# A change to a kernel

A Trainium2 kernel in raw Bass. Each change is traced through the code before it is run; then its result is given, and at the end why.

## The inputs

The reference program's inputs, by name, type and shape:

~~~text
x: float32 [16, 128, 256]
ctx_1024: float32 [16, 128, 256]
mask_Bx1xS2_ik1: int32 [16, 1, 128]
L0_ffn_in_proj_w: float32 [4, 768, 256]
L0_ffn_in_proj_b: float32 [4, 768]
L0_ffn_out_proj_w: float32 [4, 256, 256]
L0_ffn_out_proj_b: float32 [4, 256]
L0_ffn_ln1_w: float32 [4, 256]
L0_ffn_ln1_b: float32 [4, 256]
L0_ffn_lin1_w: float32 [4, 1024, 256]
L0_ffn_lin1_b: float32 [4, 1024]
L0_ffn_lin2_w: float32 [4, 256, 1024]
L0_ffn_lin2_b: float32 [4, 256]
L0_ffn_ln2_w: float32 [4, 256]
L0_ffn_ln2_b: float32 [4, 256]
L0_ffn_gate_w: float32 [4, 256]
L0_ffn_gate_b: float32 [4]
L1_xattn_Wq: float32 [256, 256]
L1_xattn_bq: float32 [256]
L1_xattn_Wk: float32 [256, 256]
L1_xattn_bk: float32 [256]
L1_xattn_Wv: float32 [256, 256]
L1_xattn_bv: float32 [256]
L1_xattn_Wo: float32 [256, 256]
L1_xattn_bo: float32 [256]
L1_ffn_index_b: int32 [512]
L1_ffn_index_t: int32 [512]
L1_ffn_sw1: float32 [128, 256]
L1_ffn_sb1: float32 [128]
L1_ffn_sw2: float32 [128, 256]
L1_ffn_sb2: float32 [128]
L1_ffn_sw3: float32 [256, 128]
L1_ffn_sb3: float32 [256]
L1_ffn_s_ln_g: float32 [128]
L1_ffn_s_ln_b: float32 [128]
L1_ffn_sg_w: float32 [1, 256]
L1_ffn_sg_b: float32 [1]
L1_ffn_eg_w: float32 [8, 256]
L1_ffn_eg_b: float32 [8]
L1_ffn_exp_bias: float32 [8]
L1_ffn_ew1: float32 [8, 128, 256]
L1_ffn_eb1: float32 [8, 128]
L1_ffn_ew2: float32 [8, 128, 256]
L1_ffn_eb2: float32 [8, 128]
L1_ffn_ew3: float32 [8, 256, 128]
L1_ffn_eb3: float32 [8, 256]
L1_ffn_sel_ln_g: float32 [128]
L1_ffn_sel_ln_b: float32 [128]
~~~

## The kernel

This version passes the check below. Parts that the changes do not touch are left out, as marked.

~~~python
import concourse.bass as bass
from concourse import mybir
from contextlib import ExitStack
B, S, D = 16, 128, 256
KC = D // 128
H, HD = 16, 16
E, TOPK = 4, 2
DFF = 1024
FC = DFF // 128
EM, HM, M = 8, 128, 512
MT = M // 128
UNITS = B * TOPK
# ... lines 13 to 21 left out
W_ALL = E * W_EXP
# ... lines 23 to 26 left out
W_CAUS = KC * 4 * D
# ... lines 28 to 33 left out
V_ALL = E * V_EXP
VC_V, VC_O, VC_SG, VC_SB, VC_ALL = 0, 256, 512, 640, 768
# ... lines 36 to 39 left out
WORD = 8
LOOP_C, LOOP_C_END = 4, 12
C_ID, C_ME, C_MO, C_RNK4, C_ID4, C_RNK8, C_M, C_HALF, C_EPS, C_POW = 0, 128, 129, 130, 134, 138, 146, 150, 151, 152
C_NEG = C_POW + WORD
C_PICK = C_NEG + 1
C_ALL = C_PICK + 2
# ... lines 46 to 53 stand in the diff
    if u < UNITS:
        return u // TOPK if u % TOPK == 0 else None
    return u - UNITS + B if u < UNITS + B else None
# ... lines 57 to 62 left out
def causal(n):
    return isinstance(n, int) and n >= UNITS
def encodes(u):
# ... lines 66 to 72 stand in the diff
    ACT = mybir.ActivationFunctionType
    AX = mybir.AxisListType
    ds = bass.ds
    stack = ExitStack()
    with stack:
        def sb(name, shape, dt=f32):
            return stack.enter_context(nc.sbuf_tensor(name, shape, dt))
        ps = stack.enter_context(nc.psum_tensor("ps", [128, 8, 512], f32))
        x = sb("x", [128, B * D])
        w_hi = sb("w_hi", [128, W_ALL], bf16)
# ... lines 83 to 88 stand in the diff
        gate_b = sb("gate_b", [128, E])
        ones = sb("ones", [128, 128])
        gmean = sb("gmean", [128, KC, B])
        gw = sb("gw", [128, KC, E])
        gate_w = sb("gate_w", [128, UNITS])
        chosen = sb("chosen", [128, UNITS], i32)
        words = sb("words", [128, UNITS // WORD], i32)
# ... lines 96 to 98 left out
        qk = sb("qk", [128, 2 * D])
# ... lines 100 to 102 left out
        khm = sb("khm", [128, KC, 2, 128], bf16)
# ... lines 104 to 119 left out
        xh = sb("xh", [128, KC, 128], bf16)
        xl = sb("xl", [128, KC, 128], bf16)
        h = sb("h", [128, DFF])
        hh = sb("hh", [128, FC, 128], bf16)
        hl = sb("hl", [128, FC, 128], bf16)
# ... lines 125 to 134 left out
        neg = pT[0:PIECES, :, :].rearrange("p h q -> p (h q)")
        neg_b = neg.bitcast(bf16).rearrange("p (n t) -> p n t", t=2)
# ... lines 137 to 142 stand in the diff
        wc_raw = pT[:, :, :].rearrange("p h q -> p (h q)")
        stage_b = stage[:, :, :].rearrange("p a w -> p (a w)").bitcast(bf16)
        wc_hi, wc_lo = stage_b[:, 0:W_CAUS], stage_b[:, W_CAUS:2 * W_CAUS]
        vc = stage[:, :, :].rearrange("p a w -> p (a w)")[:, W_CAUS:W_CAUS + VC_ALL]
        tstage = vec[:, R_STAGE:R_STAGE + 2 * TCH].rearrange("p (a w) -> p a w", a=2)
        tvec = vec[:, R_TVEC:R_TVEC + U_ALL]
        acc, fin = x1b, x1
        v2 = (v, qk[:, :].rearrange("p (h k) -> p h k", k=32))
        x1b2 = (h[:, 0:D], x1b[:, :])
        sde = h[:, 768:768 + 2 * HM]
        s12_b, s3_b = vec[:, 0:2 * D].bitcast(bf16), vec[:, V_EXP:V_EXP + D].bitcast(bf16)
        s12_hi, s12_lo = s12_b[:, 0:KC * 2 * HM], s12_b[:, KC * 2 * HM:2 * KC * 2 * HM]
        s3_hi, s3_lo = s3_b[:, 0:D], s3_b[:, D:2 * D]
        s12_raw, s3_raw = vec[:, 2 * V_EXP:2 * V_EXP + KC * 2 * HM], vec[:, 3 * V_EXP:3 * V_EXP + D]
        s12_bias, s3_bias = vec[:, 3 * V_EXP + D:3 * V_EXP + 2 * D], vec[:, V_EXP + D:V_EXP + 2 * D]
        comb = vec[:, R_COMB:R_COMB + MT * 3 * D]
        rows = w_lo[:, W_ALL - 12 * M:].bitcast(f32).rearrange("p (k m) -> p k m", m=M)
        pos, row_tmp, key_row, pick, zeros = rows[:, 0, :], rows[:, 1, :], rows[:, 2, :], rows[:, 3:5, :], rows[:, 5, 0:D]
# ... lines 161 to 165 left out
        (x_in0, x_in1, x_in2, ctx_in00, ctx_in01, ctx_in10, ctx_in11, ctx_in20, ctx_in21, cst_in, kst_in, mask_in, maskt_in,
         w_in0, w_in1, w_in2, w_in3, vec_in, b1_in, gw_in, wc_in, vc_in, tvec_in) = (sem(n) for n in (
             "x_in0", "x_in1", "x_in2", "ctx_in00", "ctx_in01", "ctx_in10", "ctx_in11", "ctx_in20", "ctx_in21", "cst_in",
             "kst_in", "mask_in", "maskt_in", "w_in0", "w_in1", "w_in2", "w_in3", "vec_in", "b1_in", "gw_in", "wc_in", "vc_in", "tvec_in"))
# ... lines 170 to 172 left out
        cst_ready, ones_ready, vones_ready, b1_zero, b1_hi, b1_ready, w_hi_ready, w_lo_ready, wc_hi_ready, wc_ready = (
            sem(n) for n in ("cst_ready", "ones_ready", "vones_ready", "b1_zero", "b1_hi", "b1_ready", "w_hi_ready",
                             "w_lo_ready", "wc_hi_ready", "wc_ready"))
        (a_stats, a_var, a_veps, a_rstd, a_q, a_T, a_hi, a_split, a_s, a_m01, a_neg, a_sm, a_sn, a_max, a_bias,
         a_p, a_pT, a_pTs, a_pv, a_rsum, a_keep, a_x, a_gstats, a_gvar, a_gveps, a_grstd, a_g, a_gm, a_gmean) = (
# ... lines 178 to 183 stand in the diff
            sem("g_" + n) for n in ("prod", "log", "fill", "dve", "exp", "words", "ready"))
        (y_stats, y_var, y_veps, y_rstd, y_ready, yT_psum, yT_hi, yT_ready) = (
# ... lines 186 to 194 left out
        (x1T_psum, x1T_hi, x1T_split, h_a, h_b, hh_a, hh_b, hl_a, hl_b, ff_psum,
         res2, l2_stats, l2_var, l2_veps, l2_rstd, l2_xn, l2_g, y2_ready, x_acc) = (
            sem(n) for n in ("x1T_psum", "x1T_hi", "x1T_split", "h_a", "h_b",
                             "hh_a", "hh_b", "hl_a", "hl_b", "ff_psum", "res2", "l2_stats", "l2_var", "l2_veps",
# ... lines 199 to 231 left out
        ohb = w_hi[:, free:free + MT * EM * 128].rearrange("p (t e k) -> p t e k", t=MT, k=128)
        free += MT * EM * 128
        xm = w_hi[:, free:free + 2 * EM * 2 * KC * 128].rearrange("p (a e c k) -> p a e c k", a=2, e=EM, k=128)
        free += 2 * EM * 2 * KC * 128
        zm = w_hi[:, free:free + 2 * EM * 2 * 128].rearrange("p (a e c k) -> p a e c k", a=2, e=EM, k=128)
# ... lines 237 to 241 left out
        selb = kst[:, K_SEL:K_SEL + 512].rearrange("p (s k) -> p s k", k=128)
        causb = kst[:, K_CS:K_CS + 256].rearrange("p (s k) -> p s k", k=128)
# ... lines 244 to 251 stand in the diff
        ctx_a = ((ctxb[:, 0, :], ctxb[:, 1, :]), (ctxc[:, :], ybo[:, 1, :]), (x1[:, :], x1b[:, :]))
        PAIRS = B // 2
# ... lines 254 to 261 left out
        yca = tuple(t[:, :, :].rearrange("p c k -> p (c k)").bitcast(f32) for t in (hh, hl))
        block = stack.enter_context(nc.Block())
        @block.sync
        def _(sp):
            sp.dma_start(x[:, 0:2 * D], x_d[:, 0:2 * D]).then_inc(x_in0, 16)
            sp.dma_start(cst[:, :], cst_d).then_inc(cst_in, 16)
            sp.dma_start(stage[:, 0, :], w_d[:, 0:QCH]).then_inc(w_in[0], 16)
            sp.dma_start(stage[:, 1, :], w_d[:, QCH:2 * QCH]).then_inc(w_in[1], 16)
            sp.dma_start(x[:, 2 * D:4 * D], x_d[:, 2 * D:4 * D]).then_inc(x_in1, 16)
            sp.dma_start(ctx_a[1][0], ctx_d[:, 2 * D:3 * D]).then_inc(ctx_in[1][0], 16)
            sp.dma_start(ctx_a[1][1], ctx_d[:, 3 * D:4 * D]).then_inc(ctx_in[1][1], 16)
            sp.dma_start(stage[:, 2, :], w_d[:, 2 * QCH:3 * QCH]).then_inc(w_in[2], 16)
            sp.dma_start(x[:, 4 * D:6 * D], x_d[:, 4 * D:6 * D]).then_inc(x_third, 16)
            sp.dma_start(stage[:, 3, :], w_d[:, 3 * QCH:4 * QCH]).then_inc(w_in[3], 16)
            sp.dma_start(ctx_a[2][0], ctx_d[:, 4 * D:5 * D]).then_inc(ctx_in[2][0], 16)
            sp.dma_start(ctx_a[2][1], ctx_d[:, 5 * D:6 * D]).then_inc(ctx_in[2][1], 16)
            sp.dma_start(kraw, kst_d).then_inc(kst_in, 16)
            sp.dma_start(x[:, 6 * D:], x_d[:, 6 * D:]).then_inc(x_in2, 16)
            sp.dma_start(idx_i[:, 0, :], ib_d).then_inc(idx_in, 16)
# ... lines 281 to 286 stand in the diff
            sp.dma_start(s3_bias, sv_d[:, D:2 * D].broadcast_to([128, D])).then_inc(sv_in, 16)
            def bias_rows(e):
                sp.dma_start(vec[:, ds(e * V_EXP + 2 * D, V_EXP - 2 * D)],
                             vec_d[:, ds(e * V_EXP + 2 * D, V_EXP - 2 * D)].broadcast_to([128, V_EXP - 2 * D])).then_inc(vec_in, 16)
            def next_quarter(i, q):
# ... lines 292 to 295 left out
                sp.dma_start(stage[:, q, :], w_d[:, ds((i + 1) * (4 * QCH) + q * QCH, QCH)]).then_inc(w_in[q], 16)
            def next_ctx(i, j):
                sp.wait_ge(a_pv, i * 2 + (j + 1))
                sp.dma_start(ctx_a[i % 3][j], ctx_d[:, ds((i + 3) * (2 * D) + j * D, D)]).then_inc(ctx_in[i % 3][j], 16)
            assert E == PAIRS // 2
# ... lines 301 to 312 left out
            sp.dma_start(wc_raw, wc_d).then_inc(wc_in, 16)
            sp.wait_ge(w_lo_ready, PAIRS * 3)
            sp.wait_ge(w_lo_quarter, PAIRS)
            sp.dma_start(vc, vc_d.broadcast_to([128, VC_ALL])).then_inc(vc_in, 16)
            sp.wait_ge(a_x, B)
            sp.dma_start(ctxc[:, :], ctx_d[:, 0:D]).then_inc(c_ctx, 16)
            def next_weights(c, j):
                sp.wait_ge(tw_lo, c - 1)
                sp.dma_start(tstage[:, j, :], tw_d[:, ds(c * TCH, TCH)]).then_inc(tw_in1 if j else tw_in0, 16)
            def next_context(b):
                sp.wait_ge(yT_psum, b + B)
                sp.dma_start(ctxc[:, :], ctx_d[:, ds(b * D, D)]).then_inc(c_ctx, 16)
            def put_tokens(b):
                sp.wait_ge(s_y, b + A1)
                sp.dma_start(comb_d[ds(b * S, S), 0:D], x[:, ds(b * D, D)]).then_inc(s_comb, 16)
                if not isinstance(b, int) or b < B - 2:
                    sp.dma_start(ytok_d[ds(b * S, S), :], t1[:, :]).then_inc(s_ytok, 16)
            def put_shared(b):
                sp.wait_ge(s_sum, b + A1)
                sp.dma_start(comb_d[ds(b * S, S), D:2 * D], acc[:, :]).then_inc(s_shared, 16)
                sp.dma_start(out[ds(b * S, S), :], fin[:, :]).then_inc(s_out, 16)
# ... lines 334 to 340 left out
            sp.dma_start(tstage[:, 0, :], tw_d[:, 0:TCH]).then_inc(tw_in0, 16)
            sp.dma_start(tstage[:, 1, :], tw_d[:, TCH:2 * TCH]).then_inc(tw_in1, 16)
            sp.dma_start(tvec, tvec_d.broadcast_to([128, U_ALL])).then_inc(tvec_in, 16)
            sp.dma_start(tg[:, :, :], tg_d).then_inc(tg_in, 16)
# ... lines 345 to 356 left out
            for b in (B - 2, B - 1):
                sp.dma_start(ytok_d[b * S:(b + 1) * S, :], zeros).then_inc(d_zeros, 16)
            sp.wait_ge(d_keys, 16 + 16)
            sp.dma_start(key_row, keys_d.broadcast_to([128, M])).then_inc(row_in, 16)
            for b in range(LOOP_C_END, B + 4):
                if served(b - 1):
                    put_tokens(b - 1)
                if b == B:
                    sp.wait_ge(oT_psum, UNITS + B)
                    sp.dma_start(tb, tb_d).then_inc(tb_in, 16)
# ... lines 367 to 377 left out
        def digit(word, k):
            return (word >> (2 * k)) & 3
        @block.tensor
        def _(pe):
            mm = nc.tensor.matmul
# ... lines 383 to 407 left out
            def pair_scores(i):
                n = counts(i)
                for j in range(2):
                    if i > 1:
                        pe.wait_ge(a_p, n[j] - 4)
                    dst = ps[:, 1 + 4 * (i % 2), 128 * j:128 * j + 128]
# ... lines 414 to 497 left out
            def row_of(e):
                return kst[:, ds(e + K_ROW, 1)].broadcast_to([128, 128])
            def projection_qk(k, base, e):
                pe.wait_ge(yT_ready, k + 1)
                for j in range(4):
                    dst = ps[:, 4, 128 * j:128 * j + 128]
# ... lines 504 to 582 left out
            def out_proj(u, base):
                pe.wait_ge(oo_split, u + 1)
                w = w_of(0, wc_hi, wc_lo, W_OUT, D, D) if base is None else w_of(base, w_hi, w_lo, W_OUT, D, D)
# ... lines 586 to 590 left out
            def hidden(u, half, base, e):
                if half == 1:
                    pe.wait_ge(x1T_split, u + 1)
                elif not isinstance(u, int) or u > 0:
                    pe.wait_ge(res2, u)
# ... lines 596 to 612 stand in the diff
                                      lambda j: w_hi[:, ds(base + (W_L2 + (j0 + j) * D), D)],
                                      lambda j: w_lo[:, ds(base + (W_L2 + (j0 + j) * D), D)],
                                      4, first=(half == 1), final=(half == 0))
                if half == 0:
# ... lines 617 to 620 left out
            def sh_first(b):
# ... lines 622 to 624 left out
                split_products(ps[:, 7, 256:256 + 2 * HM], lambda c: xh[:, c, :], lambda c: xl[:, c, :],
# ... lines 626 to 635 left out
            def block(n, slot, ex, kp, next_k=None, fetch=None):
                m, f, g = n + 1, n - 1, n - 2
                causal_n, causal_m = causal(n), causal(m)
                if not isinstance(m, int) or m > 2:
                    pe.wait_ge(hl_b, m - 2)
# ... lines 641 to 701 left out
            def block_c(b, slot, ex=None):
# ... lines 703 to 708 left out
                if more:
# ... lines 710 to 712 left out
                    elif b < 2:
                        pe.wait_ge(hl_b, m - 2)
# ... lines 715 to 751 left out
                    out_proj(n, None)
            pe.wait_ge(g_words, 1)
# ... lines 754 to 760 stand in the diff
                e = digit(words_pe[u // WORD], u % WORD)
                return e * W_EXP, e
            projection_qk(0, *ex_of(0))
            for n in range(-1, UNITS + 1):
                if n == UNITS - 2:
                    pe.wait_ge(wc_ready, 1)
                fetch = n % WORD == WORD - 4 and n // WORD + 1 < UNITS // WORD
                block(n, n % 2, lambda j: ex_of(n + j), prep_of(n + 2), batch_of(n + 2) if n < UNITS else None,
                      (lambda: words_pe.append(word_of(pe, n // WORD + 1))) if fetch else None)
# ... lines 770 to 847 left out
        def _(act):
            A = nc.scalar.activation
            def copy(dst, src):
                return nc.scalar.copy(dst, src)
            act.dma_start(mask_i, mask_d.broadcast_to([PIECES, B * S])).then_inc(mask_in, 16)
            act.dma_start(maskt_i[:, :], maskt_d).then_inc(maskt_in, 16)
            act.dma_start(ctx_a[0][0], ctx_d[:, 0:D]).then_inc(ctx_in[0][0], 16)
            act.dma_start(ctx_a[0][1], ctx_d[:, D:2 * D]).then_inc(ctx_in[0][1], 16)
            act.dma_start(gw[:, :, :], gw_d).then_inc(gw_in, 16)
            act.dma_start(gate_b[:, :], gb_d.broadcast_to([128, E])).then_inc(gw_in, 16)
            act.wait_ge(cst_in, 16)
            copy(identb[:, :], ident)
            def both_evict(i):
                for j in range(2):
                    act.wait_ge(a_T, i * 2 + (j + 1))
                    copy(yca[j], ps[:, 4 * j, :]).then_inc(a_hi, 1)
            def weights_high(i, q):
                act.wait_ge(w_in[q], i * 16 + 16)
                copy(w_hi[:, ds(i * (4 * QCH) + q * QCH, QCH)], stage[:, q, :]).then_inc(w_hi_ready, 1)
# ... lines 867 to 871 left out
            def mask_diagonals(i):
                if i == 0:
                    act.wait_ge(mask_ready, 16)
                for j in range(2):
                    b = i * 2 + j
                    A(diag[j], ident, ACT.Copy, scale=m01[:, b:b + 1]).then_inc(a_split, 1)
            def probs_evict(i):
                act.wait_ge(a_pT, i * 2 + 2)
                copy(h[:, 512:768], ps[:, 2 + 4 * (i % 2), 0:256]).then_inc(a_pTs, 2)
# ... lines 881 to 885 left out
            for i in range(PAIRS):
# ... lines 887 to 897 left out
                if i == 0:
                    act.wait_ge(kst_in, 16)
# ... lines 900 to 906 stand in the diff
            act.wait_ge(yT_psum, 1)
            copy(ycT_hi[:, 0:KC, :], ps[:, 4, 0:D].rearrange("p (c k) -> p c k", k=128)).then_inc(yT_hi, 1)
# ... lines 909 to 911 left out
            copy(wc_hi, wc_raw).then_inc(wc_hi_ready, 1)
            act.wait_ge(g_dve, 2)
            A(gl[:, 2, :], gl[:, 1, :], ACT.Exp).then_inc(g_exp, 1)
            act.wait_ge(sw_in, 32)
            copy(s12_hi, s12_raw).then_inc(sw_hi, 1)
            copy(s3_hi, s3_raw).then_inc(sw_hi, 1)
            def prep(k, n):
                act.wait_ge(yT_psum, k + 1)
                copy(ycT_hi[:, 0:n, :], ps[:, 4, 0:128 * n].rearrange("p (c k) -> p c k", k=128)).then_inc(yT_hi, 1)
# ... lines 921 to 927 left out
            def shift(u):
                act.wait_ge(mT_psum, u + 1)
                copy(mT[:, :], ps[:, 0, 0:64].bitcast(bf16)).then_inc(mT_sb, 1)
            def exps(u):
# ... lines 932 to 934 left out
                for a, done in ((0, pT_a), (1, pT_b)):
                    A(pT[:, 8 * a:8 * a + 8, :].rearrange("p h q -> p (h q)"),
                      ps[:, 2 * a:2 * a + 2, :].rearrange("p g k -> p (g k)"), ACT.Exp, scale=SCALE_H).then_inc(done, 1)
            def o_evict(u):
                act.wait_ge(oT_psum, u + 1)
                copy(oT[:, :, :], ps[:, 5, :].rearrange("p (a q) -> p a q", q=128)).then_inc(oT_sb, 1)
            def oo(u):
                act.wait_ge(oo_psum, u + 1)
                copy(ooh[:, :, :], ps[:, 5, 0:D].rearrange("p (c k) -> p c k", k=128)).then_inc(oo_hi, 1)
            def x1_hi(u):
                act.wait_ge(x1T_psum, u + 1)
# ... lines 946 to 953 stand in the diff
                    exps(n)
                qk_hi(m)
                if attends(n):
                    o_evict(n)
                if encodes(f):
# ... lines 959 to 961 left out
                if encodes(f):
# ... lines 963 to 966 left out
                if encodes(f):
                    relu(f, 0)
            def tw(c, turn, j):
                act.wait_ge(tw_in1 if j else tw_in0, turn * 16)
                copy(w_hi[:, ds(c * TCH, TCH)], tstage[:, j, :]).then_inc(tw_hi, 1)
            def sh_y(b):
                act.wait_ge(s_yT, b + A1)
                copy(xh[:, :, :], ps[:, 6, 0:D].rearrange("p (c k) -> p c k", k=128)).then_inc(s_yhi, 1)
            def sh_e(b):
# ... lines 976 to 978 left out
                A(sde[:, 0:HM], h[:, 0:HM], ACT.Tanh, scale=0.5).then_inc(s_e, 1)
            def sh_zhi(b):
                act.wait_ge(s_zT, b + A1)
                copy(hh[:, 0, :], ps[:, 6, 256:256 + HM]).then_inc(s_zhi, 1)
# ... lines 983 to 1008 left out
            for b in range(1, B):
                c = b - LOOP_C
                block_c(b, (c, c // 2 + 1, c % 2) if 0 <= c < TCHUNKS else None)
                if b == LOOP_C_END:
                    act.wait_ge(tg_in, 16)
                    copy(tg_h[:, :, :], tg[:, :, :]).then_inc(tg_hi, 1)
            sh_zhi(B - 4)
            sh_e(B - 2)
            for c in range(KC):
                act.wait_ge(d_xT, D1 + c)
                copy(xT[:, :, c, :], ps[:, c, :].rearrange("p (t k) -> p t k", k=128)).then_inc(d_xhi, 1)
            sh_y(B - 1)
            act.wait_ge(d_gb, D1)
            A(dg[:, 1, :, :], dg[:, 0, :, :], ACT.Exp, scale=-1.0).then_inc(d_ge, 1)
# ... lines 1023 to 1025 left out
            copy(ohTb, ps[0:EM, 4, :]).then_inc(d_oTs, 1)
            copy(ohT, ps[0:EM, 4, :]).then_inc(d_oTs, 1)
            def choice_half(a):
                act.wait_ge(d_bc, D1 + a)
                copy(ohb[:, 0, 4 * a:4 * a + 4, :], ps[:, 2 + a, :].rearrange("p (e k) -> p e k", k=128)).then_inc(d_ohb, 1)
            def choice(t):
                act.wait_ge(d_bc, D1 + t + 1)
                copy(ohb[:, t, :, :], ps[:, 2:4, :].rearrange("p a (e k) -> p (a e) k", k=128)).then_inc(d_ohb, 1)
            def hidden_exp(t):
# ... lines 1035 to 1038 left out
                A(de[:, HM * (t % 2):HM * (t % 2) + HM], ps[:, t % 2, 0:HM], ACT.Tanh, scale=0.5).then_inc(d_e, 1)
            def z_hi(t):
                act.wait_ge(d_zT, D1 + t)
                copy(zT[:, t % 2, 0, :], ps[:, 4 + t % 2, 0:HM]).then_inc(d_zhi, 1)
# ... lines 1043 to 1045 left out
            A(dsm[:, 4, :], dsm[:, 3, :], ACT.Exp, scale=-1.0).then_inc(d_we, 1)
# ... lines 1047 to 1055 left out
        def _(dve):
            tt, ts, stt, cp = (nc.vector.tensor_tensor, nc.vector.tensor_scalar, nc.vector.scalar_tensor_tensor,
# ... lines 1058 to 1073 left out
            nc.vector.memset(b1hl[:, :], 0.0).then_inc(b1_zero, 1)
# ... lines 1075 to 1092 left out
            def pair_maxima(i):
                dve.wait_ge(a_s, i * 2 + 2)
                nc.vector.tensor_reduce(mx[:, 0:2], ps[:, 1 + 4 * (i % 2), 0:2 * S].rearrange("p (j s) -> p j s", s=S), AX.X,
                                        ALU.max).then_inc(a_max, 2)
                dve.wait_ge(a_max, i * 2 + 2)
                ts(mx[:, 2:4], mx[:, 0:2], -SCALE_A, None, ALU.mult).then_inc(a_bias, 2)
# ... lines 1099 to 1103 left out
            def pair_x(i):
# ... lines 1105 to 1108 left out
                for j in range(2):
                    stt(xb[j], ps[:, 3 + 4 * (i % 2), D * j:D * j + D], mx[:, 8 + j:9 + j], xb[j], ALU.mult, ALU.add).then_inc(a_x, 1)
# ... lines 1111 to 1122 left out
            def gate_centred():
                dve.wait_ge(g_sums, 16)
                for c in range(KC):
                    last = stt(gw[:, c, :], ps[:, 7, 0:E], -1.0 / D, gw[:, c, :], ALU.mult, ALU.add)
                last.then_inc(g_centred, 16)
            def weights_quarter(i):
                dve.wait_ge(w_hi_ready, i * 4 + ORDER.index(OWN) + 1)
                c0 = i * (4 * QCH) + OWN * QCH
                tt(w_lo[:, c0:c0 + QCH], stage[:, OWN, :], w_hi[:, c0:c0 + QCH], ALU.subtract).then_inc(w_lo_quarter, 1)
            dve.wait_ge(maskt_in, 16)
            ts(m01[:, :], maskt_i[:, :], 0.0, None, ALU.not_equal).then_inc(mask_ready, 16)
            dve.wait_ge(x_in0, 16)
            pair_stats(0)
            pair_tokens(0)
            dve.wait_ge(mask_in, 16)
            masked_keys(0, 2 * S)
            masked_keys(2 * S, B * S)
# ... lines 1140 to 1148 stand in the diff
                    pair_x(i - 1)
                if i >= 3:
                    gate_means(i - 3)
                if i > 0:
                    gate_stats(i - 1)
                if i + 2 < PAIRS:
# ... lines 1155 to 1161 stand in the diff
                if i == 3:
                    dve.wait_ge(b1_hi, 1)
                    for c0, width, rows_f in b1f:
# ... lines 1165 to 1171 stand in the diff
                    for slot in range(2):
                        nc.vector.memset(v2[slot][:, :, HD:HD + 1], 1.0).then_inc(vones_ready, 1)
# ... lines 1174 to 1194 left out
            tt(ycT_lo[:, 0:KC, :], ps[:, 4, 0:D].rearrange("p (c k) -> p c k", k=128), ycT_hi[:, 0:KC, :],
               ALU.subtract).then_inc(yT_ready, 1)
# ... lines 1197 to 1204 left out
            stt(be(0), ps[:, 5, 0:B * E].rearrange("p (b e) -> p b e", e=E), 1.0 / S, gb, ALU.mult, ALU.add).then_inc(g_fill, 1)
# ... lines 1206 to 1220 left out
            ts(picks[:, :, 1], gs[:, 3, :], -1.0, float(E), ALU.mult, ALU.add).then_inc(g_ready, 1)
# ... lines 1222 to 1227 left out
            cp(words[:, :], gs[:, 7, 0:UNITS // WORD]).then_inc(g_words, 1)
# ... lines 1229 to 1243 left out
            def y_low(k, n):
                dve.wait_ge(yT_hi, k + 1)
                tt(ycT_lo[:, 0:n, :], ps[:, 4, 0:128 * n].rearrange("p (c k) -> p c k", k=128), ycT_hi[:, 0:n, :],
                   ALU.subtract).then_inc(yT_ready, 1)
            def bias_v(u, slot, bias):
# ... lines 1249 to 1251 left out
                tt(v2[slot][:, :, 0:HD], ps[:, 6, 0:D].rearrange("p (h d) -> p h d", d=HD),
                   bias.rearrange("p (h d) -> p h d", d=HD), ALU.add).then_inc(v_sb, 1)
# ... lines 1254 to 1264 left out
            def shift_split(u):
# ... lines 1266 to 1269 left out
                tt(mtile[:, :, 1, :], many, mtile[:, :, 0, :], ALU.subtract).then_inc(m_split, 1)
# ... lines 1271 to 1277 left out
            def o_low(u):
                dve.wait_ge(oo_hi, u + 1)
                tt(ool[:, :, :], ps[:, 5, 0:D].rearrange("p (c k) -> p c k", k=128), ooh[:, :, :],
                   ALU.subtract).then_inc(oo_split, 1)
# ... lines 1282 to 1293 left out
                normalized(x1[:, :], t1[:, :], 1).then_inc(l1_xn, 1)
            def x1_low(u):
# ... lines 1296 to 1305 stand in the diff
                tt(t2s[slot], ps[:, 7, 0:D], x1b2[slot], ALU.add).then_inc(res2, 1)
            def stats2(u, slot):
# ... lines 1308 to 1314 left out
            def add_expert(u, xb):
                dve.wait_ge(y2_ready, u + 1)
                stt(xb, y2[:, :], gate_w[:, ds(u, 1)], xb, ALU.mult, ALU.add).then_inc(x_acc, 1)
            words_dve = []
            def bias_of(u):
                return vec[:, ds(digit(words_dve[u // WORD], u % WORD) * V_EXP + (V_QKV + 2 * D), D)]
            def at(b):
                return x[:, ds(b * D, D)]
            def x3(u, b, slot):
                dve.wait_ge(proj_psum, u + 1)
                dve.wait_ge(ybo_ready, u + 1)
                tt(at(b), ps[:, 5, 0:D], ybo[:, slot, :], ALU.add).then_inc(res1, 1)
# ... lines 1327 to 1370 left out
            def block(n, slot, bias_m, add_b, ks, kp):
# ... lines 1372 to 1378 left out
                if kp is not None:
                    y_of(at(kp[1]), kp[0], UNITS if isinstance(kp[0], int) and kp[0] >= B else kp[0] * 2)
                qk_low(m)
                if encodes(f):
                    x1_low(f)
                if encodes(g):
# ... lines 1385 to 1388 left out
                if n % WORD == WORD - 3 and n // WORD + 1 < UNITS // WORD:
                    words_dve.append(word_of(dve, n // WORD + 1))
                shift_split(m)
                if attends(n):
                    o_low(n)
                if encodes(n - 3):
# ... lines 1395 to 1410 stand in the diff
                    y_stats_of(at(ks[1]), ks[0])
            def stats_c(b):
                dve.wait_ge(res1, b + (UNITS + 1))
                stats(at(b), 1, b + B, s_stats, s_var)
            def sh_y(b):
# ... lines 1416 to 1421 left out
                normalized(t1[:, :], at(b), 1).then_inc(s_y, 1)
            def sh_low(b):
                dve.wait_ge(s_yhi, b + A1)
                tt(xl[:, :, :], ps[:, 6, 0:D].rearrange("p (c k) -> p c k", k=128), xh[:, :, :],
                   ALU.subtract).then_inc(s_ysplit, 1)
# ... lines 1427 to 1429 left out
            def sh_silu(b):
                dve.wait_ge(s_e, b + A1)
                stt(h[:, 2 * HM:3 * HM], sde[:, 0:HM], 1.0, h[:, 0:HM], ALU.add, ALU.mult).then_inc(s_a, 1)
            def sh_gate(b):
# ... lines 1434 to 1436 left out
                stt(h[:, 3 * HM:4 * HM], h[:, 2 * HM:3 * HM], 0.5, h[:, HM:2 * HM], ALU.mult, ALU.mult).then_inc(s_g, 1)
# ... lines 1438 to 1445 left out
            def sh_zlow(b):
                dve.wait_ge(s_zhi, b + A1)
                tt(hl[:, 0, :], ps[:, 6, 256:256 + HM], hh[:, 0, :], ALU.subtract).then_inc(s_zsplit, 1)
# ... lines 1449 to 1498 left out
            dve.wait_ge(vec_in, 16 * E)
# ... lines 1500 to 1511 left out
            for n in range(-1, UNITS + 1):
                if n == UNITS - 1:
                    dve.wait_ge(vc_in, 16)
                block(n, n % 2, vc[:, VC_V:VC_V + D] if causal(n + 1) else bias_of(n + 1), (n - 4) // 2, stats_of(n + 3),
                      norm_of(n + 2))
# ... lines 1517 to 1522 stand in the diff
                    nc.vector.memset(zeros, 0.0).then_inc(d_zero, 1)
                if b in (LOOP_C_END + 1, LOOP_C_END + 2):
# ... lines 1525 to 1528 left out
                if b == LOOP_C_END:
                    dve.wait_ge(tvec_in, 16)
                    dve.wait_ge(tg_hi, 1)
                    tt(tg_l[:, :, :], tg[:, :, :], tg_h[:, :, :], ALU.subtract).then_inc(tg_split, 1)
            def token_low(c):
                dve.wait_ge(d_xhi, D1 + c)
                tt(xT[:, :, KC + c, :], ps[:, c, :].rearrange("p (t k) -> p t k", k=128), xT[:, :, c, :],
                   ALU.subtract).then_inc(d_xsplit, 1)
# ... lines 1537 to 1573 left out
            tt(dsm[:, 3, :], dg[:, 3, :, 0], dsm[:, 2, :], ALU.subtract).then_inc(d_diff, 1)
# ... lines 1575 to 1604 left out
            def mask_z(t):
                dve.wait_ge(d_zhi, D1 + t)
                tt(zT[:, t % 2, 1, :], ps[:, 4 + t % 2, 0:HM], zT[:, t % 2, 0, :], ALU.subtract).then_inc(d_zsplit, 1)
# ... lines 1608 to 1649 left out
        def _(pool):
# ... lines 1651 to 1706 left out
            tt(s3_lo, s3_raw, s3_hi, ALU.subtract).then_inc(sw_ready, 1)
            def at(b):
                return x[:, ds(b * D, D)]
            def y_root(k):
                rstd(0, k + 1, y_var, y_veps, y_rstd)
            def y_bias(u, k, slot, base):
# ... lines 1713 to 1715 left out
                tt(ybo[:, slot, :], y[:, :], vec[:, ds(base + V_OUT, D)], ALU.add).then_inc(ybo_ready, 1)
            def x_bias(b, slot):
                pool.wait_ge(res1, b + (UNITS - 1))
                pool.wait_ge(x_acc, b * 2 + 2)
                tt(ybo[:, slot, :], at(b), vc[:, VC_O:VC_O + D], ALU.add).then_inc(ybo_ready, 1)
            def affine1(u, base):
                pool.wait_ge(l1_xn, u + 1)
# ... lines 1723 to 1728 stand in the diff
                    pool.wait_ge(res2, u - 1)
                tt(x1b2[slot], x1[:, :], vec[:, ds(base + V_L2, D)], ALU.add).then_inc(x1b_ready, 1)
            def affine2(u, base):
                pool.wait_ge(l2_xn, u + 1)
                tt(y2[:, :], y2[:, :], vec[:, ds(base + V_G2, D)], ALU.mult).then_inc(l2_g, 1)
                pool.wait_ge(l2_g, u + 1)
                tt(y2[:, :], y2[:, :], vec[:, ds(base + V_B2, D)], ALU.add).then_inc(y2_ready, 1)
            def block(n, slot, ex, kp, km):
                m, f = n + 1, n - 1
                if encodes(f):
# ... lines 1739 to 1743 left out
                else:
                    y_bias(m, km, 1 - slot, ex(1))
# ... lines 1746 to 1754 stand in the diff
            def sh_affine(b):
                pool.wait_ge(s_gn, b + A1)
                if not isinstance(b, int) or b > 0:
                    pool.wait_ge(s_zT, b + (A1 - 1))
                tt(h[:, 512:512 + HM], h[:, 640:640 + HM], vc[:, VC_SG:VC_SG + HM], ALU.mult).then_inc(s_gg, 1)
                pool.wait_ge(s_gg, b + A1)
                tt(h[:, 512:512 + HM], h[:, 512:512 + HM], vc[:, VC_SB:VC_SB + HM], ALU.add).then_inc(s_z, 1)
            def sh_sum(b):
                pool.wait_ge(s_sh, b + A1)
                pool.wait_ge(s_out, b * 16 + 16)
                tt(fin[:, :], acc[:, :], at(b), ALU.add).then_inc(s_sum, 1)
# ... lines 1766 to 1792 left out
            pool.wait_ge(vec_in, 16 * E)
            pool.wait_ge(vc_in, 16)
            pool.wait_ge(g_words, 1)
# ... lines 1796 to 1801 stand in the diff
                    words_pool.append(word_of(pool, n // WORD + 1))
            y_root(B + 3)
            def gather(tiles, c0, c1, rows_d, done):
                for t in tiles:
                    nc.gpsimd.indirect_dma_start(out=comb[:, t * 3 * D + c0:t * 3 * D + c1], out_offset=None,
                                                 in_=rows_d[:, :],
                                                 in_offset=bass.IndirectOffsetOnAxis(ap=gidx[:, t:t + 1], axis=0)
# ... lines 1809 to 1870 left out
    return c, k, np.arange(M, dtype=np.float32)[None, :]
def _chunks(np, w):
    n = w.shape[0] // 128
    return np.concatenate([w[128 * c:128 * (c + 1)] for c in range(n)], axis=1)
def kernel(**inputs):
    import numpy as np
    import concourse.bacc as bacc
    from concourse.bass_utils import run_bass_kernel_spmd
    a = {k: np.asarray(v) for k, v in inputs.items()}
    f0 = {k[7:]: v for k, v in a.items() if k.startswith("L0_ffn_")}
    at = {k[9:]: v for k, v in a.items() if k.startswith("L1_xattn_")}
    f1 = {k[7:]: v for k, v in a.items() if k.startswith("L1_ffn_")}
    tokens = lambda t: np.ascontiguousarray(t.transpose(1, 0, 2).reshape(S, B * D))
    cat = np.concatenate
    w = cat([cat([_chunks(np, f0["in_proj_w"][e].T), _chunks(np, f0["out_proj_w"][e].T),
                  _chunks(np, f0["lin1_w"][e].T), _chunks(np, f0["lin2_w"][e].T)], axis=1) for e in range(E)], axis=1)
    wc = cat([_chunks(np, cat([at["Wq"], at["Wk"], at["Wv"]]).T), _chunks(np, at["Wo"].T)], axis=1)
# ... lines 1888 to 1895 stand in the diff
    tw = cat([_chunks(np, e12),
              cat([f1["ew3"][e].T for e in range(EM)], axis=1)], axis=1)
    tvec = cat([f1["sel_ln_g"], f1["sel_ln_b"],
                f1["sg_b"], f1["eg_b"], f1["exp_bias"]])[None, :]
    tg = cat([f1["sg_w"], f1["eg_w"]]).T.reshape(KC, 128, EM + 1).transpose(1, 0, 2)
    tb = cat([f1["eb1"], f1["eb2"], f1["eb3"]], axis=1)
    cst, kst, pos = _consts(np)
# ... lines 1903 to 1909 stand in the diff
        "cst": cst, "kst": kst, "pos": pos,
    }
    arrays = {f"in_{k}": np.ascontiguousarray(v) for k, v in arrays.items()}
    nc = bacc.Bacc("TRN2", target_bir_lowering=False, num_devices=1)
    args = [nc.dram_tensor(k, v.shape, mybir.dt.from_np(v.dtype), kind="ExternalInput").ap() for k, v in arrays.items()]
    out = nc.dram_tensor("out", (B * S, D), mybir.dt.float32, kind="ExternalOutput").ap()
    comb = nc.dram_tensor("comb", (B * S, 2 * D), mybir.dt.float32, kind="Internal").ap()
    ytok = nc.dram_tensor("ytok", (B * S, D), mybir.dt.float32, kind="Internal").ap()
    keys = nc.dram_tensor("keys", (1, M), mybir.dt.float32, kind="Internal").ap()
    encoder_kernel(nc, *args, out, comb, ytok, keys)
    r = run_bass_kernel_spmd(nc, [arrays], core_ids=[0])
    return np.asarray(r.results[0]["out"]).reshape(B, S, D)
~~~

## The check

Each version is built for the chip and then run in the instruction-level simulator with its race detector on. The run must end, and the outputs must be finite and agree with the reference within bounds. A version can fail by a data race, a semaphore race, a deadlock, NaN or inf, wrong values, a read of memory that it has not written, or a refusal by the build. The simulator fills memory that was never written with NaN and refuses most reads of bytes that still belong to an earlier tile.

## Change 1, to the kernel above

~~~diff
--- before.py
+++ after.py
@@ -46,8 +46,10 @@
 K_SEL, K_CS, K_CT, K_ROW = 0, 512, 640, 768
 NROW = E + 1
 K_ALL = K_ROW + NROW
-B_QK = DFF
-B_ALL = DFF + 2 * D
+B_QK = 0
+B_ALL = 2 * D
+B_COLS = FC
+RING = 4
 def batch_of(u):
     return u // TOPK if u < UNITS else u - UNITS + B
 def prep_of(u):
@@ -66,7 +68,7 @@
     return not isinstance(u, int) or 0 <= u < UNITS
 def served(b):
     return not isinstance(b, int) or 0 <= b < B
-def encoder_kernel(nc, x_d, ctx_d, mask_d, maskt_d, w_d, wc_d, vec_d, vc_d, b1_d, gw_d, gb_d, sw_d, sv_d, tw_d, tvec_d, tg_d, tb_d,
+def encoder_kernel(nc, x_d, ctx_d, mask_d, maskt_d, w_d, wc_d, vec_d, vc_d, b1_d, bc_d, gw_d, gb_d, sw_d, sv_d, tw_d, tvec_d, tg_d, tb_d,
                    ib_d, it_d, cst_d, kst_d, pos_d, out, comb_d, ytok_d, keys_d):
     f32, bf16, i32 = mybir.dt.float32, mybir.dt.bfloat16, mybir.dt.int32
     ALU = mybir.AluOpType
@@ -83,6 +85,8 @@
         w_lo = sb("w_lo", [128, W_ALL], bf16)
         vec = sb("vec", [128, V_ALL])
         b1hl = sb("b1hl", [128, B_ALL], bf16)
+        bcols = sb("bcols", [128, E * B_COLS])
+        bunit = sb("bunit", [128, RING, B_COLS])
         cst = sb("cst", [128, C_ALL])
         identb = sb("identb", [128, 128], bf16)
         kst = sb("kst", [128, K_ALL], bf16)
@@ -137,6 +141,7 @@
         ones_b = ones[0:PIECES, :].bitcast(bf16).rearrange("p (n t) -> p n t", t=2)
         stage = sb("stage", [128, 4, QCH])
         kraw = vec[:, 0:K_ALL]
+        hf = h[:, 512:1024]
         gl = h[:, 0:12 * B * E].rearrange("p (k j) -> p k j", j=B * E)
         gprod = h[:, 768:768 + KC * B * E].rearrange("p (c b e) -> p c b e", b=B, e=E)
         gs = h[:, 896:896 + 8 * B].rearrange("p (k b) -> p k b", b=B)
@@ -178,6 +183,7 @@
             sem("a_" + n) for n in ("stats", "var", "veps", "rstd", "q", "T", "hi", "split", "s", "m01", "neg", "sm",
                                     "sn", "max", "bias", "p", "pT", "pTs", "pv", "rsum", "keep", "x", "gstats", "gvar",
                                     "gveps", "grstd", "g", "gm", "gmean"))
+        bcols_in, hf_ready, bunit_ready = x_in2, x_in1, b1_zero
         mask_ready, neg_ready, g_sums, g_centred = a_m01, a_neg, a_sm, a_sn
         ORDER = (0, 2, 3, 1)
         g_prod, g_log, g_fill, g_dve, g_exp, g_words, g_ready = (
@@ -244,8 +250,7 @@
         halves = cst[:, C_HALF:C_HALF + 1]
         def head(g, c, s):
             return 8 * c + 2 * g + s
-        b1f = [(0, 512, v[0:NROW, :, :].rearrange("p h k -> p (h k)")), (512, 512, qk[0:NROW, :]),
-               (B_QK, D, khm[0:NROW, :, :, :].rearrange("p c s k -> p (c s k)").bitcast(f32)),
+        b1f = [(B_QK, D, khm[0:NROW, :, :, :].rearrange("p c s k -> p (c s k)").bitcast(f32)),
                (B_QK + D, D, klm[0:NROW, :, :, :].rearrange("p c s k -> p (c s k)").bitcast(f32))]
         ya, ta = (y, y2), (t1, o)
         diag = (t1[:, 128:256], o[:, 128:256])
@@ -281,6 +286,7 @@
             sp.dma_start(idx_i[:, 1, :], it_d).then_inc(idx_in, 16)
             for c0, width, rows_f in b1f:
                 sp.dma_start(rows_f, b1_d[:, c0:c0 + width]).then_inc(b1_in, 16)
+            sp.dma_start(bcols[:, :], bc_d).then_inc(bcols_in, 16)
             sp.dma_start(s12_raw, sw_d[:, 0:KC * 2 * HM]).then_inc(sw_in, 16)
             sp.dma_start(s3_raw, sw_d[:, KC * 2 * HM:]).then_inc(sw_in, 16)
             sp.dma_start(s12_bias, sv_d[:, 0:D].broadcast_to([128, D])).then_inc(sv_in, 16)
@@ -596,17 +602,17 @@
                 def w(t, c, j):
                     return t[:, ds(base + (W_L1 + 512 * half + 128 * j + c * DFF), 128)]
                 for j in range(4):
-                    b0 = 512 * half + 128 * j
                     dst = ps[:, 7 - half, 128 * j:128 * j + 128]
-                    mm(dst, b1hl[:, b0:b0 + 128], row_of(e), start=True, stop=False)
                     for c in range(KC):
-                        mm(dst, w(w_hi, c, j), xh[:, c, :], start=False, stop=False)
+                        mm(dst, w(w_hi, c, j), xh[:, c, :], start=(c == 0), stop=False)
                         mm(dst, w(w_hi, c, j), xl[:, c, :], start=False, stop=False)
                         last = mm(dst, w(w_lo, c, j), xh[:, c, :], start=False, stop=(c == KC - 1))
                 last.then_inc(h_b if half else h_a, 1)
             def second(u, half, base):
                 if half == 1:
                     pe.wait_ge(hl_b, u + 1)
+                    pe.wait_ge(hh_a, u + 1)
+                else:
                     pe.wait_ge(hl_a, u + 1)
                 j0 = 4 * half
                 last = split_products(ps[:, 7, 0:D], lambda j: hh[:, j0 + j, :], lambda j: hl[:, j0 + j, :],
@@ -754,7 +760,7 @@
             pe.wait_ge(w_lo_ready, PAIRS * 3)
             pe.wait_ge(w_lo_quarter, PAIRS)
             pe.wait_ge(w_hi_ready, PAIRS * 4)
-            pe.wait_ge(b1_ready, 4)
+            pe.wait_ge(b1_ready, 2)
             pe.wait_ge(vones_ready, 4)
             words_pe = [word_of(pe, 0)]
             def ex_of(u):
@@ -900,7 +906,7 @@
                     copy(kst[:, :], kraw).then_inc(cst_ready, 1)
                 if i == 2:
                     act.wait_ge(b1_zero, 1)
-                    act.wait_ge(b1_in, 16 * 4)
+                    act.wait_ge(b1_in, 16 * 2)
                     for c0, width, rows_f in b1f:
                         last = copy(b1hl[0:NROW, c0:c0 + width], rows_f)
                     last.then_inc(b1_hi, 1)
@@ -946,8 +952,18 @@
                 copy(xh[:, :, :], ps[:, 6, 0:D].rearrange("p (c k) -> p c k", k=128)).then_inc(x1T_hi, 1)
             def relu(u, half):
                 act.wait_ge(h_b if half else h_a, u + 1)
-                A(hh[:, 4 * half:4 * half + 4, :], ps[:, 7 - half, :].rearrange("p (c k) -> p c k", k=128),
-                  ACT.Relu).then_inc(hh_b if half else hh_a, 1)
+                act.wait_ge(bunit_ready, 1 + u + 1)
+                if half == 0:
+                    act.wait_ge(hl_b, u + 1)
+                elif u > 0:
+                    act.wait_ge(hl_a, u)
+                for j in range(4):
+                    k = 4 * half + j
+                    last = A(hf[:, 128 * j:128 * j + 128], ps[:, 7 - half, 128 * j:128 * j + 128], ACT.Relu,
+                             bias=bunit[:, u % RING, k:k + 1])
+                last.then_inc(hf_ready, 1)
+                act.wait_ge(hf_ready, 16 + u * 2 + (1 if half else 2))
+                copy(hh[:, 4 * half:4 * half + 4, :], hf.rearrange("p (c k) -> p c k", k=128)).then_inc(hh_b if half else hh_a, 1)
             def block(n, kp):
                 m, f = n + 1, n - 1
                 if attends(n):
@@ -1140,9 +1156,9 @@
             dve.wait_ge(x_in1, 16)
             pair_stats(1)
             for i in range(PAIRS):
-                pair_maxima(i)
                 if i + 1 < PAIRS:
                     pair_tokens(i + 1)
+                pair_maxima(i)
                 if i == 0:
                     gate_centred()
                 if i > 0:
@@ -1155,7 +1171,7 @@
                     if i == 0:
                         dve.wait_ge(x_third, 16)
                     if i == 1:
-                        dve.wait_ge(x_in2, 16)
+                        dve.wait_ge(x_in2, 32)
                     pair_stats(i + 2)
                 weights_quarter(i)
                 pair_sums(i)
@@ -1165,7 +1181,7 @@
                         tt(b1hl[32:32 + NROW, c0:c0 + width], rows_f, b1hl[0:NROW, c0:c0 + width],
                            ALU.subtract).then_inc(b1_ready, 1)
                 if i == 4:
-                    dve.wait_ge(b1_ready, 4)
+                    dve.wait_ge(b1_ready, 2)
                     for slot in range(2):
                         nc.vector.memset(v2[slot][:, :, :], 0.0).then_inc(vones_ready, 1)
                     dve.wait_ge(vones_ready, 2)
@@ -1296,10 +1312,6 @@
                 dve.wait_ge(x1T_hi, u + 1)
                 tt(xl[:, :, :], ps[:, 6, 0:D].rearrange("p (c k) -> p c k", k=128), xh[:, :, :],
                    ALU.subtract).then_inc(x1T_split, 1)
-            def h_low(u, half):
-                dve.wait_ge(hh_b if half else hh_a, u + 1)
-                stt(hl[:, 4 * half:4 * half + 4, :], ps[:, 7 - half, :].rearrange("p (c k) -> p c k", k=128), 0.0,
-                    hh[:, 4 * half:4 * half + 4, :], ALU.max, ALU.subtract).then_inc(hl_b if half else hl_a, 1)
             def sum2(u, slot):
                 dve.wait_ge(ff_psum, u + 1)
                 dve.wait_ge(x1b_ready, u + 1)
@@ -1395,16 +1407,12 @@
                     norm2(n - 3, 1 - slot)
                 if kp is not None:
                     y_low(kp[0], 2 * KC if isinstance(kp[0], int) and kp[0] >= B else KC)
-                if encodes(f):
-                    h_low(f, 1)
                 if attends(n):
                     if causal(n):
                         x3(n, n - UNITS, slot)
                     else:
                         sum1(n, slot)
                         stats1(n)
-                if encodes(f):
-                    h_low(f, 0)
                 if encodes(g):
                     stats2(g, slot)
                 if ks is not None:
@@ -1517,6 +1525,7 @@
             y_of(at(3), B + 3, UNITS)
             stats_c(0)
             dve.wait_ge(sv_in, 32)
+            dve.wait_ge(hl_a, UNITS)
             for b in range(1, B):
                 block_c(b, b % 2)
                 if b == LOOP_C:
@@ -1723,6 +1732,13 @@
                 tt(x1[:, :], x1[:, :], vec[:, ds(base + V_G1, D)], ALU.mult).then_inc(l1_g, 1)
                 pool.wait_ge(l1_g, u + 1)
                 tt(x1[:, :], x1[:, :], vec[:, ds(base + V_B1, D)], ALU.add).then_inc(x1_ready, 1)
+            def h_low(u, half):
+                pool.wait_ge(hh_b if half else hh_a, u + 1)
+                tt(hl[:, 4 * half:4 * half + 4, :], hf.rearrange("p (c k) -> p c k", k=128),
+                   hh[:, 4 * half:4 * half + 4, :], ALU.subtract).then_inc(hl_b if half else hl_a, 1)
+            def unit_bias(u):
+                cols = bcols[:, ds(digit(words_pool[u // WORD], u % WORD) * B_COLS, B_COLS)]
+                nc.gpsimd.tensor_copy(bunit[:, u % RING, :], cols).then_inc(bunit_ready, 1)
             def x1_bias(u, slot, base):
                 pool.wait_ge(x1_ready, u + 1)
                 if not isinstance(u, int) or u > 1:
@@ -1746,9 +1762,15 @@
                 if encodes(f):
                     affine1(f, ex(-1))
                     x1_bias(f, 1 - slot, ex(-1))
+                if encodes(f):
+                    h_low(f, 1)
                 if encodes(n - 3):
                     rstd(2, n - 2, l2_var, l2_veps, l2_rstd)
                     affine2(n - 3, ex(-3))
+                if encodes(n + 2):
+                    unit_bias(n + 2)
+                if encodes(f):
+                    h_low(f, 0)
             def tw(c, j):
                 pool.wait_ge(tw_hi, c + 1)
                 tt(w_lo[:, ds(c * TCH, TCH)], tstage[:, j, :], w_hi[:, ds(c * TCH, TCH)], ALU.subtract).then_inc(tw_lo, 1)
@@ -1796,6 +1818,8 @@
             words_pool = [word_of(pool, 0)]
             def base_of(u):
                 return digit(words_pool[u // WORD], u % WORD) * V_EXP
+            pool.wait_ge(bcols_in, 32)
+            unit_bias(0)
             for n in range(-1, UNITS + 1):
                 block(n, n % 2, lambda j: base_of(n + j), prep_of(n + 2), batch_of(n + 1))
                 if n % WORD == WORD - 3 and n // WORD + 1 < UNITS // WORD:
@@ -1888,8 +1912,8 @@
     vec = cat([cat([f0["in_proj_b"][e], f0["out_proj_b"][e], f0["lin2_b"][e], f0["ln1_w"][e], f0["ln1_b"][e],
                     f0["ln2_w"][e], f0["ln2_b"][e]]) for e in range(E)])[None, :]
     vc = cat([at["bv"], at["bo"], f1["s_ln_g"], f1["s_ln_b"]])[None, :]
-    b1 = cat([cat([f0["lin1_b"], f0["in_proj_b"][:, :2 * D]], axis=1),
-              cat([np.zeros(DFF, np.float32), at["bq"], at["bk"]])[None, :]])
+    b1 = cat([f0["in_proj_b"][:, :2 * D], cat([at["bq"], at["bk"]])[None, :]])
+    bc = f0["lin1_b"].reshape(E * B_COLS, 128).T
     e12 = cat([cat([f1["ew1"][e], f1["ew2"][e]]).T for e in range(EM)], axis=1)
     sw = cat([_chunks(np, cat([f1["sw1"], f1["sw2"]]).T), _chunks(np, f1["sw3"].T)], axis=1)
     sv = cat([f1["sb1"], f1["sb2"], f1["sb3"]])[None, :]
@@ -1903,7 +1927,7 @@
     arrays = {
         "x": tokens(a["x"]), "ctx": tokens(a["ctx_1024"]), "mask": a["mask_Bx1xS2_ik1"].reshape(1, B * S),
         "maskt": a["mask_Bx1xS2_ik1"].reshape(B, S).T,
-        "w": w, "wc": wc, "vec": vec, "vc": vc, "b1": b1,
+        "w": w, "wc": wc, "vec": vec, "vc": vc, "b1": b1, "bc": bc,
         "gw": f0["gate_w"].T.reshape(KC, 128, E).transpose(1, 0, 2), "gb": f0["gate_b"][None, :],
         "sw": sw, "sv": sv, "tw": tw, "tvec": tvec, "tg": tg, "tb": tb,
         "ib": f1["index_b"].reshape(MT, 128).T, "it": f1["index_t"].reshape(MT, 128).T,
~~~

### Trace

1. The hunks, in diff order.
 - Constants: B_QK=0, B_ALL=512, B_COLS=8, RING=4. `bc_d` becomes an argument.
 - SBUF: `bcols` [128,32], `bunit` [128,4,8], and the view `hf` = h[:,512:1024].
 - Aliases: bcols_in=x_in2, hf_ready=x_in1, bunit_ready=b1_zero.
 - `b1f` drops to two pieces. One DMA is added for `bcols`.
 - PE: `hidden` loses its bias matmul, `second` gets new waits, and b1_ready goes 4→2.
 - ACT: b1_in 64→32. `relu` goes through `hf` with a bias.
 - DVE: `pair_tokens` moves before `pair_maxima`, x_in2 becomes 32, `h_low` is removed, and a wait hl_a ≥ UNITS is added.
 - Pool: `h_low` and `unit_bias` are added.
 - Host: `b1` is cut down and `bc` is added.

2. Host layout. `bc = lin1_b.reshape(E*B_COLS,128).T` takes (4,1024) to (32,128) to (128,32), so column 8e+k holds lin1_b[e,128k+p]. In `hidden`, output block j of a half holds hidden rows 512*half+128j, and `relu` takes k=4*half+j. For half 1, j=2 the rows start at 768 and k=6, which agrees. `b1` has four rows of in_proj_b[:, :512] plus one of bq,bk: 5 by 512, with NROW=5. The two `b1f` pieces start at 0 and 256. The argument order `b1, bc` matches the dictionary. The layout is right.

3. b1 counts. Two DMAs give b1_in 32, and ACT waits 32. DVE's loop gives b1_ready 2, and PE and DVE wait 2. `b1hl` is zeroed whole by the memset before the copy. These agree.

4. x_in2 as bcols_in. The x DMA adds 16 and the bcols DMA adds 16. Can a wait be met by a mixture? DVE now waits 32 and Pool waits 32, the full total of both, so partial counts cannot satisfy either. Could the later DMA be unreachable? From the start of the sync block to the bcols line no SP wait is printed, so it issues freely. The Trainium skill's DMA page warns that intermediate values of a shared DMA semaphore say nothing; no printed wait uses 16 here any longer.

5. x_in1 as hf_ready. The DMA gives 16, which DVE waits on before `pair_stats(1)`. Unit 0: half 1 adds one and ACT waits 16+0+1=17; half 0 gives 18 and waits 18. Unit 15: 47, then 48. Unit 31: 79, then 80. ACT's first increment needs h_b ≥ 1, which descends from DVE work after its wait on 16, so the two cannot mix.

6. b1_zero as bunit_ready. The memset gives 1, `unit_bias(0)` gives 2, and `unit_bias(1)` in block −1 gives 3. `relu(u)` waits u+2: unit 0 wants 2, unit 31 wants 33, and the last `unit_bias(31)` in block 29 gives 33. ACT's wait on 1 could only be disturbed by Pool's increment, which follows g_words, itself after the attention pass. This is ordered.

7. Word index. Does `unit_bias(n+2)` outrun `words_pool`? The next word is appended after blocks 5, 13 and 21. Block 5 uses unit 7, word 0; block 6 uses unit 8, word 1, already appended. Block 22 uses unit 24, word 3, appended after block 21. No index is out of range.

8. Ring reuse. Block 2 writes slot 0 for unit 4, last read by `relu(0)`. Earlier in the same Pool block `h_low(1,1)` waits hh_b ≥ 2, and ACT reached that after `relu(0,0)` and its own hf_ready wait. Block 29 writes slot 3 for unit 31 after hh_b ≥ 29, so unit 27 is done. The ring is safe.

9. `hf` as a single buffer. `relu(u,1)` fills it, ACT waits for itself, and copies to hh. `relu(u,0)` waits hl_b ≥ u+1, which is Pool's read of half 1. `relu(u+1,1)` waits hl_a ≥ u+1, Pool's read of half 0. Old contents are gate scratch (`gl` from column 512, `gprod`, `gs`) and the attention pass's probabilities from `probs_evict`. The first write comes after x1T_split ≥ 1 from DVE, behind the words computation, so it is ordered as far as the printed users go.

10. PE banks. `second(u,1)` writes bank 7, where hidden half 0 lies. It waits hl_b and hh_a; hh_a follows all four activations reading bank 7, so no collision. `second(u,0)` waits hl_a before using hh and hl 0..3. In `hidden`, start=(c==0) starts only the first of six products, and the four column groups run one after another. That matches the skill's PSUM accumulation rule. Bank 6 reuse waits hl_b ≥ m−2, which now implies ACT has read it.

11. Deadlock. In block n, ACT `relu(f,0)` waits Pool `h_low(f,1)`, which waits `relu(f,1)`, then hidden(f,1), then DVE `x1_low(f)`. Pool's own preceding items `affine1(f)` and `x1_bias(f)` need l1_xn f+1 and res2 f−1. DVE `norm2(n-3)` now waits on Pool's rstd behind `h_low(f,1)`, yet `x1_low(f)` and `o_low(n)` stand before it in DVE. `relu(f,1)` wants hl_a ≥ f from the end of Pool block n−1. No cycle appears in the printed order; some PE block lines are left out.

12. Waits lost with DVE's `h_low`. Does `x1_low(u)` overwrite xl while hidden(u−1) reads it? It waits x1T_hi, hence the PE transpose of unit u. PE completes matmuls in order, and hidden(u−1) belongs to the preceding block. At the tail DVE waits hl_a ≥ 32 before `block_c(1)`, covering hl and h reuse by `sh_zlow` and the shared expert. ACT's sde write follows DVE sums of that phase.

13. Operand rules. Pool reads hf, hh and bcols and writes hl and bunit, all in SBUF, so the PSUM ban is not touched. The [128,1] fp32 bias is legal on ACT. SBUF use falls: b1hl drops 2048 bytes while 256 are added.

14. DVE reorder. `pair_tokens(i+1)` no longer stands behind a_s ≥ 2i+2. For i=0 it may rewrite `ya` while PE still transposes pair 0, unless it waits on a_T itself. Its body is left out, so this cannot be settled. `pair_tokens(0)` and `pair_stats(1)` precede, so its inputs are present. No cycle arises, since pair 0's tokens are already out.

15. Weighing. No printed line gives a certain fault. The riskiest new access is the single `hf` shared by both halves, closed by `act.wait_ge(hl_b, u + 1)` and `act.wait_ge(hl_a, u)`. The remaining doubt is a data race from the moved `pair_tokens`. The forecast is that the version passes.

Verdict before the run: it passes the check (chance of passing: 71 in 100).

### Result

The version passed the check.

## Why change 1 passed

A near version failed with a semaphore race:

~~~text
SemaphoreRace: SP (I-70) increments semaphore 100:x_in0 from 16 to 32 and is not ordered after DVE (I-22814)'s wait for it >= 16, which can be met by SP (I-52) (incremented it to 16) and also by this update: on hardware the wait may pass after either.
~~~

From that version to this one:

~~~diff
--- before.py
+++ after.py
@@ -184,5 +184,5 @@
                                     "sn", "max", "bias", "p", "pT", "pTs", "pv", "rsum", "keep", "x", "gstats", "gvar",
                                     "gveps", "grstd", "g", "gm", "gmean"))
-        bcols_in, hf_ready, bunit_ready = x_in0, x_in1, b1_zero
+        bcols_in, hf_ready, bunit_ready = x_in2, x_in1, b1_zero
         mask_ready, neg_ready, g_sums, g_centred = a_m01, a_neg, a_sm, a_sn
         ORDER = (0, 2, 3, 1)
@@ -1172,5 +1172,5 @@
                         dve.wait_ge(x_third, 16)
                     if i == 1:
-                        dve.wait_ge(x_in2, 16)
+                        dve.wait_ge(x_in2, 32)
                     pair_stats(i + 2)
                 weights_quarter(i)
~~~

The easiest break is in the counters reused under new names. `bcols_in` is `x_in2`, so two SP DMAs raise one semaphore: the load of `x[:, 6 * D:]` and the load of `bcols`, each by 16. SP has no wait between them, so nothing orders the second's increment after DVE's wait for the first, or after the first's increment. The line that keeps it right is `dve.wait_ge(x_in2, 32)`. The two DMAs add 32 in all, so both must land, as Pool's `pool.wait_ge(bcols_in, 32)` also demands.

The near version aliased `x_in0` instead. Its message names SP's increment of `x_in0` from 16 to 32 and a DVE wait for >= 16, likely `dve.wait_ge(x_in0, 16)` before `pair_stats(0)`. Either DMA could meet that wait. Moving the alias and raising the wait to 32 removes this.

The rule is stated by the message. The Trainium skill's DMA page supports it for the chip: with two DMAs in flight on one semaphore, a partial total does not show which data landed.

The other aliases are safe by order. ACT's first `hf_ready` increment follows DVE's `x_in1` wait through the data chain, and Pool's `bunit_ready` increments follow `g_words`.

The trace in hindsight. The forecast was right. Step 4 decided it: it names both x_in2 DMAs, the full total of 32 and the skill's warning about intermediate values. Step 15 ranks `hf` as the riskiest access, while the near run shows a fault at the DMA semaphore; its quoted closing waits for `hf` are nevertheless correct.

The counts 17, 18, 47, 48, 79, 80 and 33 recount correctly, as do the 2048 bytes dropped and 256 added.

Step 14 left open whether the moved `pair_tokens` overwrites live data, because its body is left out; the pass settles this for the checker. Steps 9, 11 and 12 also rest partly on left-out lines.

To carry over. When a change reuses a DMA's semaphore for a second DMA, check every wait on it: one at the first DMA's count races unless the second increment is ordered after that wait or after the first DMA's increment, or the wait is raised to the sum of both.
